# A change to a kernel

A Trainium2 kernel in raw Bass. Each change is traced through the code before it is run; then its result is given, and at the end why.

## The inputs

From the reference program:

~~~python
kernel_name = 'mk_seq_preln_d1_jaxref_r8_23dd58'
~~~

The reference program's inputs, by name, type and shape:

~~~text
L0_attn_hidden: float32 [8, 512, 128]
L0_attn_w_norm_in: float32 [128]
L0_attn_w_in_proj: float32 [128, 1544]
L0_attn_conv_w: float32 [256, 1, 4]
L0_attn_conv_b: float32 [256]
L0_attn_w_dt: float32 [8, 256]
L0_attn_b_dt: float32 [256]
L0_attn_A_log: float32 [8]
L0_attn_D: float32 [8]
L0_attn_w_norm_out: float32 [256]
L0_attn_w_out_proj: float32 [256, 128]
L0_ffn_gate_w: float32 [128, 4]
L0_ffn_gate_b: float32 [4]
L0_ffn_sw1: float32 [2, 128, 512]
L0_ffn_sb1: float32 [2, 512]
L0_ffn_sw2: float32 [2, 512, 128]
L0_ffn_sb2: float32 [2, 128]
L0_ffn_rw1: float32 [4, 128, 512]
L0_ffn_rb1: float32 [4, 512]
L0_ffn_rw2: float32 [4, 512, 128]
L0_ffn_rb2: float32 [4, 128]
~~~

## The kernel

This version passes the check below. Parts that the changes do not touch are left out, as marked.

~~~python
from contextlib import ExitStack
import numpy as np
import concourse.bass as bass
from concourse import mybir
ALU = mybir.AluOpType
ACT = mybir.ActivationFunctionType
AX_X = mybir.AxisListType.X
F32 = mybir.dt.float32
F32R = mybir.dt.float32r
BF16 = mybir.dt.bfloat16
P = 128
NCH = 4
SEQ = NCH * P
DI = 256
NB = DI // P
NH = 8
NP = NH // 2
HD = DI // NH
NS = 64
NG = 6
NE = 4
NF = 4
# ... lines 23 to 26 left out
CHUNKS_FROM = 12
# ... lines 28 to 32 left out
def nth(s, per, k):
    if isinstance(s, int) and s * per + k <= 0:
        return None
    return s * per + k
def is_seq(s, n):
    return isinstance(s, int) and s == n
def build(nc, a, out):
    n_seq = a["hidden"].shape[0]
    x_dram = a["hidden"].rearrange("s (c p) d -> s p c d", p=P)
    out_dram = out.rearrange("s (c p) d -> s p c d", p=P)
    with ExitStack() as ctx:
        def sb(name, shape, dt=F32):
            return ctx.enter_context(nc.sbuf_tensor(name, shape, dt))
        def sem(name):
            return ctx.enter_context(nc.semaphore(name))
        bank = [ctx.enter_context(nc.psum_tensor(f"bank{i}", [P, 512], F32)) for i in range(8)]
        HID = bank[0:2]
# ... lines 50 to 67 stand in the diff
        BT = sb("BT", [P, NP, SEQ])
        CT = sb("CT", [P, NP, SEQ])
        w_raw = CT[:].rearrange("p n t -> p (n t)")[:, 0:1544]
# ... lines 71 to 77 left out
        b2r = cols[:, 26:30]
# ... lines 79 to 101 left out
        def late_part(n):
            used[0] += n
            return late[:, used[0] - n:used[0]]
# ... lines 105 to 120 left out
        cv = sb("cv", [P, NB, SEQ])
        xs = sb("xs", [P, NCH, DI])
        szT = sb("szT", [P, NB, SEQ])
# ... lines 124 to 141 stand in the diff
        sq = sb("sq", [P, NB, SEQ])
# ... lines 143 to 156 left out
        gexp = sb("gexp", [P, NCH, NE])
        gsum = sb("gsum", [P, NCH])
        gw_n = sb("gw_n", [P, NCH, NE])
# ... lines 160 to 171 stand in the diff
        term = late_part(SEQ)
# ... lines 173 to 178 stand in the diff
        cols_psum, cols_set, wdt_col_set, wdtT_psum, wdtT_set = (sem(n) for n in ("cols_psum", "cols_set", "wdt_col_set", "wdtT_psum", "wdtT_set"))
        wdt_psum, wh_set, wdth_set, weights_set = (sem(n) for n in ("wdt_psum", "wh_set", "wdth_set", "weights_set"))
        a_exp_set, a_neg_set, b2_set, w_out_set = (sem(n) for n in ("a_exp_set", "a_neg_set", "b2_set", "w_out_set"))
        gfold_psum, gfold_set, gwh_set, gwl_set = (sem(n) for n in ("gfold_psum", "gfold_set", "gwh_set", "gwl_set"))
# ... lines 183 to 199 left out
        c_ready = sem("c_ready")
        c2_ready = sem("c2_ready")
# ... lines 202 to 207 left out
        dt_log = sem("dt_log")
# ... lines 209 to 222 stand in the diff
        btok_ready = sem("btok_ready")
        g_psum = sem("g_psum")
        mg_ready = sem("mg_ready")
        xw_ready = sem("xw_ready")
        y_psum = sem("y_psum")
        s_psum = sem("s_psum")
        state_step = sem("state_step")
        y_steps = sem("y_steps")
# ... lines 231 to 249 left out
        gate_steps = sem("gate_steps")
# ... lines 251 to 258 stand in the diff
        second_done = sem("second_done")
        shared_ready = sem("shared_ready")
        term_ready = sem("term_ready")
        acc_ready = sem("acc_ready")
        outT_psum = sem("outT_psum")
        out_ready = sem("out_ready")
        out_stored = sem("out_stored")
# ... lines 266 to 268 left out
        def bodies(eng, opening, body):
            opening()
            body(1, 0, None)
            body(2, 1, 0)
            with eng.Fori(3, n_seq - 1) as s:
                body(s, s - 1, s - 2)
            body(n_seq - 1, n_seq - 2, n_seq - 3)
            body(None, n_seq - 1, n_seq - 2)
            body(None, None, n_seq - 1)
# ... lines 278 to 280 left out
        def at(k):
            return slice(k * P, (k + 1) * P)
        @block.sync
        def _(sp_eng):
# ... lines 285 to 297 left out
            for h in range(NH):
                q, b = h % 4, h // 4
# ... lines 300 to 313 stand in the diff
            mm = nc.tensor.matmul
            def split(dst, stat_h, stat_l, mov_h, mov_l):
                mm(dst, stat_h, mov_l, start=True, stop=False)
                mm(dst, stat_l, mov_h, start=False, stop=False)
                return mm(dst, stat_h, mov_h, start=False, stop=True)
            def keep_busy(dst, n):
                for _ in range(n):
                    mm(dst[:], w1h[:, 0, 0:P], w1h[:, 1, :], start=True, stop=True)
            def keep_busy_early(n):
                for _ in range(n):
# ... lines 324 to 330 stand in the diff
                ins.then_inc(hnT_psum, 1)
            def proj(s, j):
                dst = MAIN[j % 4 if j > 1 else 1]
                if j == 1 and is_seq(s, 0):
                    dst = MAIN[0]
# ... lines 336 to 339 left out
                if j == 1 and not is_seq(s, 0):
                    pe.wait_ge(xpad_ready, nth(s, 2, 1))
# ... lines 342 to 348 stand in the diff
                    pe.wait_ge(xpad_ready, nth(s, 2, 2))
# ... lines 350 to 353 left out
                if j >= 10:
                    dst = MAIN[j - 10]
# ... lines 356 to 370 left out
            def x_tokens(s, i):
# ... lines 372 to 374 left out
                for j in range(2):
                    for b in range(NB):
                        ins = nc.tensor.transpose(MAIN[2 + i][:, at(2 * j + b)], yT[:, b, at(2 * i + j)], ident[:])
                ins.then_inc(xtok_psum, 1)
            def lcs(s, prev, older):
                if older is not None:
                    pe.wait_ge(out_ready, nth(older, 1, 1))
# ... lines 382 to 428 stand in the diff
                    for hf in range(2):
                        q = slice(NS * hf, NS * hf + NS)
# ... lines 431 to 443 stand in the diff
                    for n in range(NP):
                        ins = mm(MAIN[1][:, n * 64:(n + 1) * 64], btok[:, at(n)], xw[:, n, :, :].rearrange("p t d -> p (t d)"),
# ... lines 446 to 452 stand in the diff
                        for k in range(2):
                            n = 2 * b + k
                            mm(MAIN[0][64 * k:64 * k + 64, at(b)], state[:, (c - 1) % 2, n, :], CTe[:, n, :], start=True, stop=False)
                    if b == 0:
                        pe.wait_ge(mg_ready, nth(s, 8, 2 * c + 2))
                    for q in range(4):
                        h = 4 * b + q
                        ins = mm(MAIN[0][HD * q:HD * q + HD, at(b)], xs[:, c, h * HD:(h + 1) * HD], mg[:, h % 2, h // 2, :],
                                 start=c == 0, stop=True)
# ... lines 462 to 468 stand in the diff
                if c == NCH - 1:
                    ins.then_inc(ssq_psum, 1)
            def out_projection(s, c):
                if c == 0:
                    pe.wait_ge(mg_ready, nth(s, 8, 8))
# ... lines 474 to 478 left out
            def f_transposes(s, prev):
                for c in range(NCH):
                    pe.wait_ge(fn_ready, nth(prev, 4, c + 1))
                    ins = nc.tensor.transpose(TR[:, at(c)], fn[:, c, :], ident[:])
                ins.then_inc(fT_psum, 1)
            def gate(prev):
                pe.wait_ge(fTl_ready, nth(prev, 1, 1))
                for c in range(NCH):
                    ins = split(TR[:, c * NE:(c + 1) * NE], fTh[:, at(c)], fTl[:, at(c)], gwh[:], gwl[:])
                ins.then_inc(gate_psum, 1)
# ... lines 489 to 506 stand in the diff
                g, k = divmod(b, NF)
# ... lines 508 to 511 left out
                split(HID[b % 2][:], w1h[:, g, at(k)], w1l[:, g, at(k)], fTh[:], fTl[:]).then_inc(hid_psum, 1)
            def second(prev, b):
# ... lines 514 to 525 left out
                if is_seq(prev, 0) and b == 0:
                    pe.wait_ge(w2l_set, NG)
                mm(FOUT[:], w2h[:, g, k, :], act_l[:, r, :], start=begins, stop=False)
# ... lines 529 to 535 stand in the diff
            def fold_weights(g):
# ... lines 537 to 557 left out
            def scan_part(s, prev, older, i):
                if i == 2:
                    proj(s, 2)
                    proj(s, 3)
                if i == 3:
                    proj(s, 4)
                if i == 4:
                    proj(s, 5)
                    proj(s, 6)
                    proj(s, 7)
                if i in (5, 6):
                    proj(s, i + 3)
                    x_tokens(s, i - 5)
                if i == 7:
                    proj(s, 10)
                    proj(s, 11)
                if i in (8, 9):
# ... lines 575 to 593 stand in the diff
                        if c == NCH - 2 and not is_seq(s, n_seq - 1):
                            hn_transposes(s + 1)
            def body(s, prev, older):
                for i in range(NBLK):
                    if s is None and prev is not None and 0 < i <= LATE:
                        keep_busy(MAIN[0], 4)
                    if is_seq(s, 1) and i in (0, 1, 3):
                        keep_busy(FOUT, 4)
# ... lines 602 to 617 stand in the diff
                        first(*new)
                    if prev is not None and i == LATE - 1:
                        f_transposes(s, prev)
                    if old := block_at(i - LAG, prev, older):
                        second(*old)
                if prev is not None:
                    second(prev, NBLK - LATE - 2)
                    second(prev, NBLK - LATE - 1)
                if s is not None:
                    scan_end(s)
# ... lines 628 to 634 left out
            def opening():
# ... lines 636 to 657 left out
                lcs(0, None, None)
# ... lines 659 to 675 stand in the diff
                    if c == 0:
# ... lines 677 to 684 left out
        def _(act):
# ... lines 686 to 719 left out
            def softplus(s):
# ... lines 721 to 723 left out
                nc.scalar.activation(sp[:], sp[:], ACT.Ln, bias=1.0).then_inc(dt_log, 1)
            def gate_exps(prev):
                act.wait_ge(gate_logits, nth(prev, 2, 2))
                nc.scalar.activation(gexp[:], lg[:], ACT.Exp).then_inc(gate_exp, 1)
# ... lines 728 to 741 stand in the diff
                    act.wait_ge(second_done, v)
                nc.scalar.activation(act_h[:, b % RING, :], HID[b % 2][:], ACT.Relu).then_inc(act_h_ready, 1)
            def keep_x1(prev, older):
                if older is not None:
                    act.wait_ge(out_ready, nth(older, 1, 1))
                act.wait_ge(x1_ready, nth(prev, 4, 4))
                nc.scalar.copy(x1_kept[:], x1).then_inc(x1_kept_ready, 1)
            def shared_out(prev):
# ... lines 750 to 752 left out
                nc.scalar.activation(acc, FOUT[:], ACT.Identity, bias=b2sum[:], scale=0.5).then_inc(shared_ready, 1)
# ... lines 754 to 776 stand in the diff
                    act.wait_ge(ssq_psum, v)
                nc.scalar.activation(sq[:, :, at(c)], yT[:, :, at(c)], ACT.Square).then_inc(sq_ready, 1)
            def scan_part(s, i):
                if i == 2:
                    nc.scalar.preload_act_table_set("silu_and_others")
                if i in (3, 4):
                    silu_z(s, i - 3)
                    silu_x(s, i - 3)
                if i == 4:
                    b_copy(s, 0)
                    b_copy(s, 1)
                if i in (5, 6):
                    b_copy(s, i - 3)
                    xs_copy(s, i - 5)
                if i in (7, 8, 9):
                    c_copy(s, i - 6)
                if i == 9:
                    chunk_decays(s)
                if i >= CHUNKS_FROM:
                    c, step = divmod(i - CHUNKS_FROM, 3)
                    if step == 0:
                        decays(s, c)
                    if step == 1:
                        if c > 0:
                            squares(s, c - 1)
                        if c < NCH - 1:
                            growth(s, c + 1)
                        elif not is_seq(s, n_seq - 1):
                            x_copy(s + 1, 0)
                    if step == 2 and c == NCH - 2 and not is_seq(s, n_seq - 1):
                        hT(s + 1)
            def body(s, prev, older):
# ... lines 809 to 817 stand in the diff
                        keep_x1(prev, older)
                    if new := block_at(i, prev, older):
                        relu(*new)
                    if s is not None and i == 4:
                        nc.scalar.preload_act_table_set("natural_log_exp_and_others")
                        softplus(s)
                    if prev is not None and i == 6:
                        gate_exps(prev)
                    if prev is not None and i == 7 + LATE + LAG:
                        shared_out(prev)
                if s is not None:
                    scan_end(s)
# ... lines 830 to 892 left out
        def _(dve):
# ... lines 894 to 964 left out
            def dt_decay(s):
                dve.wait_ge(dt_log, nth(s, 1, 1))
                v_.tensor_tensor(dtv[:], dtv[:], sp[:], ALU.max).then_inc(dt_steps, 1)
# ... lines 968 to 992 stand in the diff
            def attend(s, c, step):
                if step == 1:
                    for hf in range(2):
                        dve.wait_ge(g_psum, nth(s, 8, 2 * c + hf + 1))
# ... lines 997 to 1009 stand in the diff
                        dve.wait_ge(s_psum, nth(s, 3, c + 1))
                        own = MAIN[1][:, 0:256].rearrange("p (n d) -> p n d", n=NP)
# ... lines 1012 to 1057 left out
            def logits(prev):
# ... lines 1059 to 1061 left out
                dve.wait_ge(gate_logits, nth(prev, 2, 1))
# ... lines 1063 to 1069 stand in the diff
                v_.reciprocal(gsum[:], gsum[:]).then_inc(gate_steps, 1)
                step(2)
                v_.tensor_tensor(gw_n[:], gexp[:], gsum[:].unsqueeze(2).to_broadcast([P, NCH, NE]), ALU.mult).then_inc(gate_steps, 1)
# ... lines 1073 to 1078 left out
                v_.tensor_tensor(level[:].rearrange("p c e j -> p c (e j)"), level[:].rearrange("p c e j -> p c (e j)"),
                                 lower[:].rearrange("p e j -> p (e j)").unsqueeze(1).to_broadcast([P, NCH, NE * NE]),
                                 ALU.mult).then_inc(gate_steps, 1)
                step(6)
                v_.tensor_tensor(above[:], above[:], level[:], ALU.max).then_inc(gate_steps, 1)
# ... lines 1084 to 1096 stand in the diff
                v_.scalar_tensor_tensor(act_l[:, r, :], HID[b % 2][:], 0.0, f(act_h[:, r, :]), ALU.max, ALU.subtract)\
# ... lines 1098 to 1107 stand in the diff
                if (v := nth(prev, 16, 0)) is not None:
                    dve.wait_ge(out_stored, v)
                v_.tensor_tensor(out_t.rearrange("p c d -> p (c d)"), TR[:], x1_kept[:].rearrange("p c d -> p (c d)"), ALU.add)\
                    .then_inc(out_ready, 1)
            def scan_part(s, i):
                last = is_seq(s, n_seq - 1)
                if i == 7:
# ... lines 1115 to 1124 stand in the diff
                    attend(s, *divmod(i - CHUNKS_FROM, 3))
                if i == 15 and not last:
                    norm1(s + 1)
                if i == 18 and not last:
                    norm1_apply(s + 1)
            def body(s, prev, older):
# ... lines 1131 to 1174 left out
            def opening():
# ... lines 1176 to 1196 left out
                dt_decay(0)
# ... lines 1198 to 1206 stand in the diff
                for i in range(CHUNKS_FROM, NBLK):
                    c, step = divmod(i - CHUNKS_FROM, 3)
# ... lines 1209 to 1222 left out
        def _(pool):
# ... lines 1224 to 1232 left out
            def opening():
                for t, v in ((ident, 0.0), (half, -0.5), (state, 0.0)):
                    g.memset(t[:], v).then_inc(zeros_set, 1)
                g.memset(xpad[:, :, 0:TAPS - 1], 0.0).then_inc(zeros_set, 1)
# ... lines 1237 to 1264 stand in the diff
                        weigh(0, c)
                        if c > 0:
                            grown(0, c)
                    if i == 16:
                        rsqrt1(1)
                    if step == 2 and c < NCH - 1:
                        w2_low(2 * c)
                        w2_low(2 * c + 1)
                rsqrt_y(0)
# ... lines 1274 to 1279 left out
            def grown(s, c):
                pool.wait_ge(grow_ready, nth(s, 3, c))
                if c == 1:
                    pool.wait_ge(c_ready, nth(s, 1, 1))
# ... lines 1284 to 1290 stand in the diff
                        pool.wait_ge(xs_ready, nth(s, 2, 2))
                    pool.wait_ge(decay_ready, nth(s, 8, 2 * c + hf + 1))
                    if c < NCH - 1:
# ... lines 1294 to 1303 stand in the diff
                if e == 0:
# ... lines 1305 to 1307 left out
                g.tensor_tensor(acc, acc, term, ALU.add).then_inc(acc_ready, 1)
            def body(s, prev, older):
                last = is_seq(s, n_seq - 1)
                if prev is not None:
                    rsqrt2(prev)
                if older is not None:
                    add_term(older, 3)
                for i in range(CHUNKS_FROM, NBLK):
                    c, step = divmod(i - CHUNKS_FROM, 3)
                    if s is not None and step == 0:
                        weigh(s, c)
                        if c > 0:
                            grown(s, c)
                    if s is not None and i == 16 and not last:
                        rsqrt1(s + 1)
                    if prev is not None and i in (15 + LAG, 19 + LAG):
                        add_term(prev, (i - 15 - LAG) // 4)
                if prev is not None:
                    add_term(prev, 2)
                if s is not None:
                    rsqrt_y(s)
# ... lines 1329 to 1331 left out
def kernel(**inputs):
# ... lines 1333 to 1337 left out
    for name in ["L0_attn_" + n for n in _INS] + ["L0_ffn_" + n for n in _FFN]:
        v = np.ascontiguousarray(inputs[name])
        arrays[name + "_dram"] = v
        args[name.split("_", 2)[2]] = nc.dram_tensor(name + "_dram", v.shape, _mybir.dt.from_np(v.dtype), kind="ExternalInput").ap()
    out = nc.dram_tensor("out_dram", inputs["L0_attn_hidden"].shape, _mybir.dt.float32, kind="ExternalOutput").ap()
# ... lines 1343 to 1345 left out
~~~

## The check

Each version is built for the chip and then run in the instruction-level simulator with its race detector on. The run must end, and the outputs must be finite and agree with the reference within bounds. A version can fail by a data race, a semaphore race, a deadlock, NaN or inf, wrong values, a read of memory that it has not written, or a refusal by the build. The simulator fills memory that was never written with NaN and refuses most reads of bytes that still belong to an earlier tile. The race detector takes semaphore waits and drains, with what follows from them, as order. Queue order serves between TensorE's matmuls and transposes, except in the row-tile case below; on another engine it does not order a compute instruction's write after an earlier compute instruction's read, whatever the distance. It also counts as data races, when nothing orders them, two engines on one PSUM bank and 32-partition quadrant, reads included; two matmuls from different row tiles of one tiling mode into one bank and quadrant; and two Pool instructions in which different Q7 cores both read or both write the same 16 partitions, the cores being counted from each operand's start partition. A wait on an engine's compute instruction covers its earlier compute instructions. Most reads of SBUF or PSUM bytes last written under another tensor's name are refused, padding included.

## Change 1, to the kernel above

~~~diff
--- before.py
+++ after.py
@@ -50,18 +50,13 @@
         FOUT = bank[2]
         TR = bank[3]
         MAIN = bank[4:8]
-        TR_BF = TR[:, 0:256].bitcast(BF16)
-        B2_BF = MAIN[2][:, 0:256].bitcast(BF16)
+        lc_dram = nc.dram_tensor("lc_rows", [P, P], F32, kind="Internal").ap()
+        gk_dram = nc.dram_tensor("gk_rows", [P, P], F32, kind="Internal").ap()
         ident = sb("ident", [P, P])
-        ident_bf = sb("ident_bf", [P, P], BF16)
         ones = sb("ones", [P, P])
         center = sb("center", [P, P])
         upto = sb("upto", [P, P])
         turn = sb("turn", [P, 2])
-        pick_head = sb("pick_head", [3 * NH, NH, P], BF16)
-        pick_expert = sb("pick_expert", [3 * NE, NE, P], BF16)
-        one_head = sb("one_head", [3 * NH, NH])
-        one_expert = sb("one_expert", [3 * NE, NE])
         lower = sb("lower", [P, NE, NE])
         carrier = sb("carrier", [P, RING + 1])
         half = sb("half", [P, 8])
@@ -124,18 +119,14 @@
         dtv = sb("dtv", [P, NCH, DI])
         sp = sb("sp", [P, NCH, DI])
         dsum = sb("dsum", [P, NCH * NH])
-        dta = sb("dta", [P, NCH * NH])
+        dta = sb("dta", [P, (NCH - 1) * NH + 32])
         lneg = sb("lneg", [P, NCH, NH])
-        tdx = sb("tdx", [P, NCH, NP])
-        rem1 = sb("rem1", [P, NCH, NH])
-        rem2 = sb("rem2", [P, NCH, NH])
-        lparts = sb("lparts", [P, NCH, 3, NH], BF16)
-        lT = sb("lT", [3 * NH, SEQ], BF16)
+        lcsT = sb("lcsT", [P, P])
         btok = sb("btok", [P, NP * P])
-        decay = sb("decay", [P, 2, NP, P])
+        seg = sb("seg", [P, 2, NH, P])
         mg = sb("mg", [P, 2, NP, P])
         xw = sb("xw", [P, NP, 2, HD])
-        grow = sb("grow", [P, NP, P])
+        grow = sb("grow", [P, 2, NP, P])
         CTe = sb("CTe", [P, NP, P])
         state = sb("state", [P, 2, NP, 2 * HD])
         state_m = sb("state_m", [P, NP, 2 * HD])
@@ -160,12 +151,9 @@
         above = sb("above", [P, NCH, NE, NE])
         level = sb("level", [P, NCH, NE, NE])
         rank = sb("rank", [P, NCH * NE])
-        kept = sb("kept", [P, NCH, NE])
-        grem1 = sb("grem1", [P, NCH, NE])
-        grem2 = sb("grem2", [P, NCH, NE])
-        gparts = sb("gparts", [P, NCH, 3, NE], BF16)
-        gT = sb("gT", [3 * NE, SEQ], BF16)
-        wbc = late_part(NE * SEQ).rearrange("p (e t) -> p e t", e=NE)
+        kept = sb("kept", [P, (NCH - 1) * NE + 32])
+        gT = sb("gT", [P, P])
+        wbc = late_part(NE * SEQ).rearrange("p (c e t) -> p c e t", c=NCH, e=NE)
         act_h = sb("act_h", [P, RING, SEQ], F32R)
         act_l = sb("act_l", [P, RING, SEQ], F32R)
         acc = late_part(SEQ)
@@ -173,6 +161,8 @@
         out_t = late_part(NCH * P).rearrange("p (c d) -> p c d", c=NCH)
         def f(ap):
             return ap.bitcast(F32)
+        def decay(c):
+            return seg[:, c % 2].rearrange("p (n t) l -> p t n l", t=2)
         rows_in, wn_in_in, win_in, wdt_in, small_in, d_in = (sem(n) for n in ("rows_in", "wn_in_in", "win_in", "wdt_in", "small_in", "d_in"))
         bdt_in, alog_in, conv_in, wf1_in, wf2_in = (sem(n) for n in ("bdt_in", "alog_in", "conv_in", "wf1_in", "wf2_in"))
         zeros_set, tables_set = sem("zeros_set"), sem("tables_set")
@@ -209,14 +199,11 @@
         dt_steps = sem("dt_steps")
         lcs_psum = sem("lcs_psum")
         lneg_ready = sem("lneg_ready")
-        tdx_ready = sem("tdx_ready")
-        grow_psum = sem("grow_psum")
         grow_ready = sem("grow_ready")
         cte_ready = sem("cte_ready")
-        lpart_steps = sem("lpart_steps")
-        lT_psum = sem("lT_psum")
         lT_ready = sem("lT_ready")
-        seg_psum = sem("seg_psum")
+        lc_written = sem("lc_written")
+        seg_in = [sem("seg_even_in"), sem("seg_odd_in")]
         decay_ready = sem("decay_ready")
         decay_masked = sem("decay_masked")
         btok_psum = sem("btok_psum")
@@ -251,8 +238,8 @@
         gate_kept = sem("gate_kept")
         gT_psum = sem("gT_psum")
         gT_ready = sem("gT_ready")
-        wbc_psum = sem("wbc_psum")
-        wbc_ready = sem("wbc_ready")
+        gk_written = sem("gk_written")
+        wbc_in = sem("wbc_in")
         hid_psum = sem("hid_psum")
         act_h_ready = sem("act_h_ready")
         act_l_ready = sem("act_l_ready")
@@ -300,14 +287,50 @@
                 sp_eng.dma_start(d_col[q * HD:(q + 1) * HD, b:b + 1], a["D"][h:h + 1].partition_broadcast(HD)).then_inc(d_in, 16)
             def opening():
                 body(0, None, None)
+            def segments(s, c):
+                sp_eng.dma_start(seg[:, c % 2].rearrange("p h l -> p (h l)"),
+                                 lc_dram[32 * c:32 * c + NH, :].rearrange("h l -> (h l)").partition_broadcast(P)).then_inc(seg_in[c % 2], 16)
             def body(s, prev, older):
+                if older is not None:
+                    sp_eng.wait_ge(out_ready, nth(older, 1, 1))
+                    sp_eng.dma_start(out_dram[older], out_t).then_inc(out_stored, 16)
+                if s is not None:
+                    if (v := nth(s, 32, 0)) is not None:
+                        sp_eng.wait_ge(seg_in[0], v)
+                        sp_eng.wait_ge(seg_in[1], v)
+                    sp_eng.wait_ge(lT_ready, nth(s, 1, 1))
+                    sp_eng.dma_start(lc_dram, lcsT[:]).then_inc(lc_written, 16)
+                    if (v := nth(s, 8, 0)) is not None:
+                        sp_eng.wait_ge(mg_ready, v)
+                        sp_eng.wait_ge(xw_ready, nth(s, 6, 0))
+                    sp_eng.wait_ge(lc_written, nth(s, 16, 16))
+                    segments(s, 0)
+                    segments(s, 1)
+                if prev is not None:
+                    if (v := nth(prev, 16, 0)) is not None:
+                        sp_eng.wait_ge(wbc_in, v)
+                    sp_eng.wait_ge(gT_ready, nth(prev, 1, 1))
+                    sp_eng.dma_start(gk_dram, gT[:]).then_inc(gk_written, 16)
                 if s is not None and not is_seq(s, n_seq - 1):
                     sp_eng.wait_ge(xr_ready, nth(s, 4, 4))
                     sp_eng.dma_start(x_in[:], x_dram[s + 1]).then_inc(x_loaded, 16)
-                if older is not None:
-                    sp_eng.wait_ge(out_ready, nth(older, 1, 1))
-                    sp_eng.dma_start(out_dram[older], out_t).then_inc(out_stored, 16)
-            bodies(sp_eng, opening, body)
+                if prev is not None:
+                    if (v := nth(prev, 4, 0)) is not None:
+                        sp_eng.wait_ge(term_ready, v)
+                    sp_eng.wait_ge(gk_written, nth(prev, 16, 16))
+                    sp_eng.dma_start(wbc.rearrange("p c e t -> p c (e t)"),
+                                     gk_dram.rearrange("(c q) t -> c q t", c=NCH)[:, 0:NE, :].rearrange("c e t -> c (e t)").partition_broadcast(P))\
+                        .then_inc(wbc_in, 16)
+                if s is not None:
+                    for c in (2, 3):
+                        sp_eng.wait_ge(mg_ready, nth(s, 8, 2 * c - 2))
+                        sp_eng.wait_ge(xw_ready, nth(s, 6, 2 * c - 2))
+                        segments(s, c)
+            opening()
+            for s in range(1, n_seq):
+                body(s, s - 1, s - 2 if s > 1 else None)
+            body(None, n_seq - 1, n_seq - 2)
+            body(None, None, n_seq - 1)
             sp_eng.wait_ge(out_stored, 16 * n_seq)
         @block.tensor
         def _(pe):
@@ -324,7 +347,7 @@
                     mm(FOUT[:, 0:P], ident[:], ident[:], start=True, stop=True)
             def hn_transposes(s):
                 if (v := nth(s, 3, 0)) is not None:
-                    pe.wait_ge(grow_ready, v)
+                    pe.wait_ge(btok_ready, v)
                 for c in range(NCH):
                     pe.wait_ge(hn_ready, nth(s, 4, c + 1))
                     ins = nc.tensor.transpose(TR[:, at(c)], hn[:, c, :], ident[:])
@@ -342,7 +365,7 @@
                 if j == 4 and (v := nth(s, 8, 0)) is not None:
                     pe.wait_ge(y_steps, v)
                 if j == 0 and (v := nth(s, 8, 0)) is not None:
-                    pe.wait_ge(decay_ready, v)
+                    pe.wait_ge(state_step, v)
                 if j == 2 and (v := nth(s, 4, 0)) is not None:
                     pe.wait_ge(x1_ready, v)
                 if j in (4, 5):
@@ -382,47 +405,30 @@
                 elif prev is not None:
                     pe.wait_ge(gate_logits, nth(prev, 2, 2))
                 if is_seq(s, 0):
-                    pe.wait_ge(tables_set, 13)
+                    pe.wait_ge(tables_set, 4)
                 pe.wait_ge(dt_steps, nth(s, 3, 3))
                 sums = FOUT if is_seq(s, 0) else TR
-                mm(sums[:, 0:32], upto[:], dta[:], start=True, stop=True)
-                mm(sums[:, 32:64], ones[:], dta[:], start=True, stop=True).then_inc(lcs_psum, 1)
-            def l_transposes(s):
-                pe.wait_ge(tdx_ready, nth(s, 2, 2))
-                pe.wait_ge(lpart_steps, nth(s, 5, 5))
-                if is_seq(s, 0):
-                    pe.wait_ge(gfold_set, 1)
-                for c in range(NCH):
-                    ins = nc.tensor.transpose(TR_BF[0:3 * NH, at(c)], lparts[:, c, :, :].rearrange("p a h -> p (a h)"), ident_bf[:])
-                ins.then_inc(lT_psum, 1)
-            def segments(s, c):
-                for hf in range(2):
-                    dst = MAIN[hf]
-                    if c == 0 and hf == 0:
-                        pe.wait_ge(lT_ready, nth(s, 1, 1))
-                        pe.wait_ge(c_ready, nth(s, 1, 1))
-                        pe.wait_ge(c2_ready, nth(s, 3, 1))
-                    if c > 0 and hf == 0:
-                        pe.wait_ge(y_steps, nth(s, 8, 2 * c))
-                    if c > 0 and hf == 1:
-                        pe.wait_ge(state_step, nth(s, 8, (2, 5, 8)[c - 1]))
-                    for n in range(NP):
-                        ins = mm(dst[:, at(n)], pick_head[:, 2 * n + hf, :], lT[:, at(c)], start=True, stop=True)
-                    ins.then_inc(seg_psum, 1)
+                mm(sums[:, 0:32], upto[:], dta[:, 0:32], start=True, stop=True)
+                for c in range(NCH):
+                    ins = mm(sums[32 * c:32 * c + 32, P:2 * P], dta[:, c * NH:c * NH + 32], upto[:], start=True, stop=True)
+                ins.then_inc(lcs_psum, 1)
             def b_tokens(s, c):
                 if c == 0:
-                    pe.wait_ge(lT_ready, nth(s, 1, 1))
+                    pe.wait_ge(lneg_ready, nth(s, 1, 1))
                     pe.wait_ge(b_ready, nth(s, 4, 4))
+                    if is_seq(s, 0):
+                        pe.wait_ge(gfold_set, 1)
                 else:
-                    pe.wait_ge(grow_ready, nth(s, 3, c))
+                    pe.wait_ge(btok_ready, nth(s, 3, c))
                 for n in range(NP):
                     ins = nc.tensor.transpose(TR[:, at(n)], BT[:, n, at(c)], ident[:])
                 ins.then_inc(btok_psum, 1)
             def gram(s, c, prev):
                 if c == 0:
+                    pe.wait_ge(c_ready, nth(s, 1, 1))
                     pe.wait_ge(c2_ready, nth(s, 3, 3))
                     if prev is not None:
-                        pe.wait_ge(wbc_ready, nth(prev, 4, 4))
+                        pe.wait_ge(gT_ready, nth(prev, 1, 1))
                 else:
                     pe.wait_ge(mg_ready, nth(s, 8, 2 * c))
                 for n in range(NP):
@@ -431,13 +437,9 @@
                         ins = mm(MAIN[2 + hf][:, at(n)], BT[q, n, at(c)], CT[q, n, at(c)], start=True, stop=True)
                         if n == NP - 1:
                             ins.then_inc(g_psum, 1)
-            def growth_rows(s, c):
-                pe.wait_ge(btok_ready, nth(s, 3, c))
-                for n in range(NP):
-                    ins = mm(TR[:, at(n)], pick_head[:].rearrange("r h l -> r (h l)")[:, 2 * n * P + NS:2 * n * P + NS + P], lT[:, at(c)], start=True, stop=True)
-                ins.then_inc(grow_psum, 1)
             def y_product(s, c):
-                pe.wait_ge(decay_ready, nth(s, 8, 2 * c + 2))
+                if c > 0:
+                    pe.wait_ge(state_step, nth(s, 8, (2, 5, 8)[c - 1]))
                 if c < NCH - 1:
                     pe.wait_ge(btok_ready, nth(s, 3, c + 1))
                     pe.wait_ge(xw_ready, nth(s, 6, 2 * c + 2))
@@ -446,7 +448,7 @@
                                  start=True, stop=True)
                     ins.then_inc(s_psum, 1)
                 if c > 0:
-                    pe.wait_ge(state_step, nth(s, 8, (2, 5, 8)[c - 1]))
+                    pe.wait_ge(y_steps, nth(s, 8, 2 * c))
                     pe.wait_ge(cte_ready, nth(s, 3, c))
                 for b in range(NB):
                     if c > 0:
@@ -462,7 +464,7 @@
                 ins.then_inc(y_psum, 1)
             def sum_squares(s, c):
                 if c == 0 and is_seq(s, n_seq - 1):
-                    pe.wait_ge(grow_ready, nth(s, 3, 3))
+                    pe.wait_ge(btok_ready, nth(s, 3, 3))
                 pe.wait_ge(sq_ready, nth(s, 4, c + 1))
                 for b in range(NB):
                     ins = mm(TR[:, c:c + 1], sq[:, b, at(c)], ones[:, 0:1], start=(b == 0), stop=(b == NB - 1))
@@ -489,18 +491,10 @@
             def g_transposes(s, prev):
                 if s is not None:
                     pe.wait_ge(c2_ready, nth(s, 3, 2))
-                pe.wait_ge(gate_steps, nth(prev, 13, 13))
-                for c in range(NCH):
-                    ins = nc.tensor.transpose(B2_BF[0:3 * NE, at(c)], gparts[:, c, :, :].rearrange("p a h -> p (a h)"), ident_bf[:])
+                pe.wait_ge(gate_kept, nth(prev, 1, 1))
+                for c in range(NCH):
+                    ins = mm(MAIN[2][32 * c:32 * c + 32, 0:P], kept[:, c * NE:c * NE + 32], ident[:], start=True, stop=True)
                 ins.then_inc(gT_psum, 1)
-            def weight_rows(s, prev, e):
-                if e == 0:
-                    pe.wait_ge(gT_ready, nth(prev, 1, 1))
-                if e == 0 and s is not None:
-                    pe.wait_ge(c2_ready, nth(s, 3, 3))
-                if e >= 2:
-                    pe.wait_ge(wbc_ready, nth(prev, 4, e - 1))
-                mm(MAIN[3 - e % 2][:], pick_expert[:, e, :], gT[:], start=True, stop=True).then_inc(wbc_psum, 1)
             def first(prev, b):
                 if is_seq(prev, 0) and b == 0:
                     pe.wait_ge(w1l_set, NG)
@@ -529,7 +523,7 @@
                 mm(FOUT[:], w2l[:, g, k, :], act_h[:, r, :], start=False, stop=False)
                 mm(FOUT[:], w2h[:, g, k, :], act_h[:, r, :], start=False, stop=ends).then_inc(second_done, 1)
             def fold_gate():
-                pe.wait_ge(tables_set, 5)
+                pe.wait_ge(tables_set, 4)
                 pe.wait_ge(small_in, 3 * 16)
                 pe.wait_ge(hTl_ready, 1)
                 mm(TR[:, 0:NE], center[:], gw[:], start=True, stop=True).then_inc(gfold_psum, 1)
@@ -575,19 +569,13 @@
                     proj(s, i + 4)
                 if i == 9:
                     lcs(s, prev, older)
-                if i == 10:
-                    l_transposes(s)
                 if i >= CHUNKS_FROM:
                     c, step = divmod(i - CHUNKS_FROM, 3)
-                    if step == 0:
-                        segments(s, c)
-                        if c < NCH - 1:
-                            b_tokens(s, c)
+                    if step == 0 and c < NCH - 1:
+                        b_tokens(s, c)
                     if step == 1:
                         gram(s, c, prev)
-                        if c < NCH - 1:
-                            growth_rows(s, c + 1)
-                        elif not is_seq(s, n_seq - 1):
+                        if c == NCH - 1 and not is_seq(s, n_seq - 1):
                             proj(s + 1, 0)
                     if step == 2:
                         y_product(s, c)
@@ -602,16 +590,11 @@
                     if prev is not None:
                         if i == 5:
                             gate(prev)
-                    if s is not None and i != CHUNKS_FROM:
+                    if s is not None:
                         scan_part(s, prev, older, i)
                     if prev is not None:
                         if i == 10:
                             g_transposes(s, prev)
-                        if i in (11, 12):
-                            weight_rows(s, prev, 2 * i - 22)
-                            weight_rows(s, prev, 2 * i - 21)
-                    if s is not None and i == CHUNKS_FROM:
-                        scan_part(s, prev, older, i)
                     if older is not None and i == 7:
                         out_transposes(prev, older)
                     if new := block_at(i, prev, older):
@@ -659,17 +642,13 @@
                 proj(0, 10)
                 proj(0, 11)
                 proj(0, 12)
-                l_transposes(0)
                 proj(0, 13)
                 for c in range(NCH):
-                    segments(0, c)
                     if c < NCH - 1:
                         b_tokens(0, c)
                     gram(0, c, None)
                     fold_weights((1, 3, 4, 5)[c])
-                    if c < NCH - 1:
-                        growth_rows(0, c + 1)
-                    else:
+                    if c == NCH - 1:
                         proj(1, 0)
                     fold_bias((1, 2, 4, 5)[c])
                     y_product(0, c)
@@ -728,14 +707,10 @@
             def chunk_decays(s):
                 act.wait_ge(lcs_psum, nth(s, 1, 1))
                 sums = FOUT if is_seq(s, 0) else TR
+                if (v := nth(s, 16, 0)) is not None:
+                    act.wait_ge(lc_written, v)
+                nc.scalar.copy(lcsT[:], sums[:, P:2 * P]).then_inc(lT_ready, 1)
                 nc.scalar.mul(lneg[:].rearrange("p c h -> p (c h)"), sums[:, 0:32], -1.0).then_inc(lneg_ready, 1)
-                tot = sums[:, 32:64].rearrange("p (c n t) -> p c n t", n=NP, t=2)
-                for t in range(2):
-                    q = slice(64 * t, 64 * t + 64)
-                    nc.scalar.activation(tdx[q, :, :], tot[q, :, :, t], ACT.Exp).then_inc(tdx_ready, 1)
-            def weight_copy(prev, e):
-                act.wait_ge(wbc_psum, nth(prev, 4, e + 1))
-                nc.scalar.copy(wbc[:, e, :], MAIN[3 - e % 2][:]).then_inc(wbc_ready, 1)
             def relu(prev, b):
                 act.wait_ge(hid_psum, nth(prev, NBLK, b + 1))
                 if (v := nth(prev, NBLK, b + 1 - RING)) is not None:
@@ -754,23 +729,27 @@
             def decays(s, c):
                 if c == 0:
                     act.wait_ge(lneg_ready, nth(s, 1, 1))
+                act.wait_ge(seg_in[c % 2], nth(s, 32, 16 * (c // 2) + 16))
+                if c > 0:
+                    act.wait_ge(grow_ready, nth(s, 3, c))
                 for hf in range(2):
-                    act.wait_ge(seg_psum, nth(s, 8, 2 * c + hf + 1))
-                    if hf == 0 and (v := nth(s, 8, 2 * c)) is not None:
-                        act.wait_ge(mg_ready, v)
-                    if c > 0 and hf == 0:
-                        act.wait_ge(xw_ready, nth(s, 6, 2 * c))
                     for n in range(NP):
-                        ins = nc.scalar.activation(decay[:, hf, n, :], MAIN[hf][:, at(n)], ACT.Exp, bias=lneg[:, c, 2 * n + hf:2 * n + hf + 1])
+                        ins = nc.scalar.activation(decay(c)[:, hf, n, :], decay(c)[:, hf, n, :], ACT.Exp,
+                                                   bias=lneg[:, c, 2 * n + hf:2 * n + hf + 1])
                     ins.then_inc(decay_ready, 1)
                 if c < NCH - 1:
                     act.wait_ge(btok_psum, nth(s, 3, c + 1))
                     nc.scalar.copy(btok[:], TR[:]).then_inc(btok_ready, 1)
             def growth(s, c):
-                act.wait_ge(grow_psum, nth(s, 3, c))
+                act.wait_ge(seg_in[c % 2], nth(s, 32, 16 * (c // 2) + 16))
                 if (v := nth(s, 3, c - 1)) is not None:
                     act.wait_ge(cte_ready, v)
-                nc.scalar.activation(grow[:].rearrange("p n l -> p (n l)"), TR[:], ACT.Exp).then_inc(grow_ready, 1)
+                if (v := nth(s, 8, 3 if c == 3 else 0)) is not None:
+                    act.wait_ge(state_step, v)
+                for t in range(2):
+                    q = slice(NS * t, NS * t + NS)
+                    ins = nc.scalar.activation(grow[q, c % 2], decay(c)[q, t], ACT.Exp)
+                ins.then_inc(grow_ready, 1)
             def squares(s, c):
                 act.wait_ge(yz_ready, nth(s, 4, c + 1))
                 if c == 0 and (v := nth(s, 1, 0)) is not None:
@@ -809,9 +788,6 @@
                 for i in range(NBLK):
                     if prev is not None and i == LATE - 1:
                         fT(prev)
-                    if prev is not None and i in (11, 12):
-                        weight_copy(prev, 2 * i - 22)
-                        weight_copy(prev, 2 * i - 21)
                     if s is not None:
                         scan_part(s, i)
                     if prev is not None and i == 9:
@@ -968,25 +944,8 @@
                 dve.wait_ge(dt_steps, nth(s, 3, 1))
                 v_.tensor_reduce(dsum[:], dtv[:].rearrange("p c (h d) -> p (c h) d", d=HD), AX_X, ALU.add).then_inc(dt_steps, 1)
                 dve.wait_ge(dt_steps, nth(s, 3, 2))
-                v_.tensor_tensor(dta[:].rearrange("p (c h) -> p c h", h=NH), dsum[:].rearrange("p (c h) -> p c h", h=NH),
+                v_.tensor_tensor(dta[:, 0:NCH * NH].rearrange("p (c h) -> p c h", h=NH), dsum[:].rearrange("p (c h) -> p c h", h=NH),
                                  a_neg[:].unsqueeze(1).to_broadcast([P, NCH, NH]), ALU.mult).then_inc(dt_steps, 1)
-            def three_parts(src, parts, r1, r2, steps, s, per, first):
-                v_.tensor_copy(parts[:, :, 0, :], src).then_inc(steps, 1)
-                dve.wait_ge(steps, nth(s, per, first + 1))
-                v_.tensor_tensor(r1[:], src, parts[:, :, 0, :], ALU.subtract).then_inc(steps, 1)
-                dve.wait_ge(steps, nth(s, per, first + 2))
-                v_.tensor_copy(parts[:, :, 1, :], r1[:]).then_inc(steps, 1)
-                dve.wait_ge(steps, nth(s, per, first + 3))
-                v_.tensor_tensor(r2[:], r1[:], parts[:, :, 1, :], ALU.subtract).then_inc(steps, 1)
-                dve.wait_ge(steps, nth(s, per, first + 4))
-                v_.tensor_copy(parts[:, :, 2, :], r2[:]).then_inc(steps, 1)
-            def l_parts(s):
-                dve.wait_ge(tdx_ready, nth(s, 2, 2))
-                sums = FOUT if is_seq(s, 0) else TR
-                three_parts(sums[:, 0:32].rearrange("p (c h) -> p c h", h=NH), lparts, rem1, rem2, lpart_steps, s, 5, 0)
-            def lT_copy(s):
-                dve.wait_ge(lT_psum, nth(s, 1, 1))
-                v_.tensor_copy(lT[:], TR_BF[0:3 * NH, :]).then_inc(lT_ready, 1)
             def c_copy(s, b):
                 dve.wait_ge(proj_psum, made(s, b + 10))
                 v_.tensor_copy(CT[:, b, :], MAIN[b][:]).then_inc(c_ready, 1)
@@ -997,13 +956,14 @@
                         dve.wait_ge(decay_masked, nth(s, 8, 2 * c + hf + 1))
                         if hf == 0 and (v := nth(s, 4, c)) is not None:
                             dve.wait_ge(y_psum, v)
-                        v_.tensor_tensor(mg[:, hf, :, :].rearrange("p n l -> p (n l)"), MAIN[2 + hf][:],
-                                         decay[:, hf, :, :].rearrange("p n l -> p (n l)"), ALU.mult).then_inc(mg_ready, 1)
+                        v_.tensor_tensor(mg[:, hf], MAIN[2 + hf][:].rearrange("p (n l) -> p n l", n=NP), decay(c)[:, hf], ALU.mult)\
+                            .then_inc(mg_ready, 1)
                 if step == 2:
                     if c < NCH - 1:
                         first = (0, 2, 5)[c]
                         if c > 0:
-                            v_.tensor_tensor(state_m[:], state[:, (c - 1) % 2], tdx[:, c, :].unsqueeze(2).to_broadcast([P, NP, 2 * HD]),
+                            dve.wait_ge(grow_ready, nth(s, 3, c))
+                            v_.tensor_tensor(state_m[:], state[:, (c - 1) % 2], grow[:, c % 2, :, P - 1:P].to_broadcast([P, NP, 2 * HD]),
                                              ALU.mult).then_inc(state_step, 1)
                             dve.wait_ge(state_step, nth(s, 8, first + 1))
                             first += 1
@@ -1063,7 +1023,7 @@
                 v_.tensor_tensor(lg[:], raw, gmax[:].unsqueeze(2).to_broadcast([P, NCH, NE]), ALU.subtract).then_inc(gate_logits, 1)
             def top_two(prev):
                 def step(k):
-                    dve.wait_ge(gate_steps, nth(prev, 13, k))
+                    dve.wait_ge(gate_steps, nth(prev, 8, k))
                 dve.wait_ge(gate_exp, nth(prev, 1, 1))
                 v_.tensor_reduce(gsum[:], gexp[:], AX_X, ALU.add).then_inc(gate_steps, 1)
                 step(1)
@@ -1084,13 +1044,13 @@
                 step(7)
                 v_.tensor_reduce(rank[:], above[:].rearrange("p c e j -> p (c e) j"), AX_X, ALU.add).then_inc(gate_steps, 1)
                 step(8)
-                v_.scalar_tensor_tensor(kept[:].rearrange("p c e -> p (c e)"), rank[:], 1.5, gw_n[:].rearrange("p c e -> p (c e)"),
+                v_.scalar_tensor_tensor(kept[:, 0:NCH * NE], rank[:], 1.5, gw_n[:].rearrange("p c e -> p (c e)"),
                                         ALU.is_lt, ALU.mult).then_inc(gate_kept, 1)
-                dve.wait_ge(gate_kept, nth(prev, 1, 1))
-                three_parts(kept[:], gparts, grem1, grem2, gate_steps, prev, 13, 8)
             def gT_copy(prev):
                 dve.wait_ge(gT_psum, nth(prev, 1, 1))
-                v_.tensor_copy(gT[:], B2_BF[0:3 * NE, :]).then_inc(gT_ready, 1)
+                if (v := nth(prev, 16, 0)) is not None:
+                    dve.wait_ge(gk_written, v)
+                v_.tensor_copy(gT[:], MAIN[2][:, 0:P]).then_inc(gT_ready, 1)
             def act_low(prev, b):
                 r = b % RING
                 dve.wait_ge(act_h_ready, nth(prev, NBLK, b + 1))
@@ -1098,10 +1058,11 @@
                     .then_inc(act_l_ready, 1)
             def routed_out(prev, e):
                 dve.wait_ge(second_done, nth(prev, NBLK, 12 + 4 * e))
-                dve.wait_ge(wbc_ready, nth(prev, 4, 4))
+                dve.wait_ge(wbc_in, nth(prev, 16, 16))
                 if (v := nth(prev, 4, e)) is not None:
                     dve.wait_ge(acc_ready, v)
-                v_.scalar_tensor_tensor(term, FOUT[:], b2r[:, e:e + 1], wbc[:, e, :], ALU.add, ALU.mult).then_inc(term_ready, 1)
+                v_.scalar_tensor_tensor(term.rearrange("p (c t) -> p c t", c=NCH), FOUT[:].rearrange("p (c t) -> p c t", c=NCH),
+                                        b2r[:, e:e + 1], wbc[:, :, e, :], ALU.add, ALU.mult).then_inc(term_ready, 1)
             def store(prev):
                 dve.wait_ge(x1_kept_ready, nth(prev, 1, 1))
                 dve.wait_ge(outT_psum, nth(prev, 1, 1))
@@ -1115,10 +1076,6 @@
                     c_copy(s, 0)
                 if i == 6:
                     dt_decay(s)
-                if i == 9:
-                    l_parts(s)
-                if i == 10:
-                    lT_copy(s)
                 if i == 11:
                     residual(s)
                 if i >= CHUNKS_FROM:
@@ -1198,9 +1155,7 @@
                 xs_copy(0, 0)
                 xs_copy(0, 1)
                 gate_sums()
-                l_parts(0)
                 c_copy(0, 0)
-                lT_copy(0)
                 residual(0)
                 split_small()
                 dve.wait_ge(d_in, 8 * 16)
@@ -1237,28 +1192,16 @@
                 pool.wait_ge(zeros_set, 4)
                 g.affine_select(out=ident[:], in_=ident[:], pattern=[[-1, P]], compare_op=ALU.not_equal, fill=1.0, base=0,
                                 channel_multiplier=1).then_inc(tables_set, 1)
-                for t, v in ((ident_bf, 0.0), (ones, 1.0), (upto, 1.0), (turn, 0.0), (one_head, 0.0),
-                             (one_expert, 0.0), (lower, 1.0), (center, -1.0 / P)):
-                    g.memset(t[:], v).then_inc(zeros_set, 1)
+                for t, v in ((ones[:], 1.0), (upto[:], 1.0), (turn[:], 0.0), (lower[:], 1.0), (center[:], -1.0 / P), (dta[:, NCH * NH:], 0.0), (kept[:, NCH * NE:], 0.0)):
+                    g.memset(t, v).then_inc(zeros_set, 1)
                 rsqrt1(0)
-                pool.wait_ge(zeros_set, 12)
-                g.affine_select(out=ident_bf[:], in_=ident_bf[:], pattern=[[-1, P]], compare_op=ALU.not_equal, fill=1.0, base=0,
-                                channel_multiplier=1).then_inc(tables_set, 1)
+                pool.wait_ge(zeros_set, 11)
                 g.affine_select(out=upto[:], in_=upto[:], pattern=[[1, P]], compare_op=ALU.is_ge, fill=0.0, base=0,
                                 channel_multiplier=-1).then_inc(tables_set, 1)
                 g.affine_select(out=lower[:], in_=lower[:], pattern=[[1, NE], [-1, NE]], compare_op=ALU.is_gt, fill=0.0, base=0,
                                 channel_multiplier=0).then_inc(tables_set, 1)
                 g.affine_select(out=center[:], in_=center[:], pattern=[[-1, P]], compare_op=ALU.not_equal, fill=1.0 - 1.0 / P, base=0,
                                 channel_multiplier=1).then_inc(tables_set, 1)
-                k = 5
-                for t, n in ((one_head, NH), (one_expert, NE)):
-                    for part in range(3):
-                        g.affine_select(out=t[:], in_=t[:], pattern=[[-1, n]], compare_op=ALU.not_equal, fill=1.0,
-                                        base=-part * n, channel_multiplier=1).then_inc(tables_set, 1)
-                        k += 1
-                        pool.wait_ge(tables_set, k)
-                g.tensor_copy(pick_head[:], one_head[:].unsqueeze(2).to_broadcast([3 * NH, NH, P])).then_inc(tables_set, 1)
-                g.tensor_copy(pick_expert[:], one_expert[:].unsqueeze(2).to_broadcast([3 * NE, NE, P])).then_inc(tables_set, 1)
                 for i in range(CHUNKS_FROM, NBLK):
                     c, step = divmod(i - CHUNKS_FROM, 3)
                     if step == 0:
@@ -1284,7 +1227,7 @@
                     pool.wait_ge(c2_ready, nth(s, 3, 3))
                 if (v := nth(s, 4, c)) is not None:
                     pool.wait_ge(y_psum, v)
-                g.tensor_tensor(CTe[:], CT[:, :, at(c)], grow[:], ALU.mult).then_inc(cte_ready, 1)
+                g.tensor_tensor(CTe[:], CT[:, :, at(c)], grow[:, c % 2], ALU.mult).then_inc(cte_ready, 1)
             def weigh(s, c):
                 for hf in range(2):
                     if c == 0 and hf == 0:
@@ -1294,10 +1237,10 @@
                         if hf == 0 and (v := nth(s, 3, c)) is not None:
                             pool.wait_ge(s_psum, v)
                         g.tensor_tensor(xw[:, :, hf, :], xs[:, c, :].rearrange("p (n t d) -> p n t d", n=NP, t=2)[:, :, hf, :],
-                                        decay[:, hf, :, P - 1:P].to_broadcast([P, NP, HD]), ALU.mult).then_inc(xw_ready, 1)
+                                        decay(c)[:, hf, :, P - 1:P].to_broadcast([P, NP, HD]), ALU.mult).then_inc(xw_ready, 1)
                     else:
                         g.tensor_tensor(turn[:, hf:hf + 1], xs[:, c, 0:1], half[:, 0:1], ALU.mult)
-                    g.affine_select(out=decay[:, hf, :, 0:P - 1], in_=decay[:, hf, :, 0:P - 1], pattern=[[0, NP], [1, P - 1]],
+                    g.affine_select(out=decay(c)[:, hf, :, 0:P - 1], in_=decay(c)[:, hf, :, 0:P - 1], pattern=[[0, NP], [1, P - 1]],
                                     compare_op=ALU.is_ge, fill=0.0, base=0, channel_multiplier=-1).then_inc(decay_masked, 1)
             def add_term(prev, e):
                 pool.wait_ge(term_ready, nth(prev, 4, e + 1))
~~~

### Trace

1. The hunks, in order.
 - Buffers: `lc_dram` and `gk_dram` are new DRAM tensors. `ident_bf`, `pick_*`, `one_*`, `tdx`, the three-part buffers and `lT` go. `dta` widens to 56 columns and `kept` to 44. `lcsT`, `seg[P,2,8,128]` and a doubled `grow` appear; `gT` is fp32; `wbc` is reordered to (c e t).
 - Semaphores: seven go; `lc_written`, `seg_in[2]`, `gk_written` and `wbc_in` come.
 - SP: unrolled body with six DMAs more per sequence.
 - PE: `lcs` rewritten; `l_transposes`, `segments`, `growth_rows`, `weight_rows` removed; waits moved.
 - ACT: `lcsT` copy, in-place `decays`, `growth` from `seg`; `weight_copy` removed.
 - DVE: splits removed; `grow` supplies the state decay; `gate_steps` per 13 becomes 8.
 - Pool: seven memsets, tables_set total 4.

2. Space. Added bytes per partition: 8192+2048+512+224+176+512 = 11664. Removed: `decay` 4096, `grow` 2048, `pick_head` 2048, `pick_expert` 1024, `lT` 1024, old `gT` 1024, and over 1000 in small ones, so above 12200. The total shrinks. Semaphores fall by two.

3. Values of `lcs`. Slice `dta[:, c*NH:c*NH+32]` for c=3 is 24:56, inside 56. Columns 32:56 come from the Pool memset. Output row 32c+h, column l is the sum of dta[k, 8c+h] over k<=l, the cumulative sum the old matmul gave. Output partitions 0/32/64/96 with M=32 are legal column tiles. All 128 rows of `sums[:, P:2P]` are written, so the `lcsT` copy reads no unwritten byte. Each `start=True` clears bits, not data, as the Trainium skill's PSUM page states, so columns 0:32 survive.

4. Are the padding zeros ordered? zeros_set: 4 early memsets plus 7 gives 11, and Pool waits for 11 before upto, lower and center. tables_set reaches 1+3 = 4; `lcs` at sequence 0 and `fold_gate` wait for 4. That orders the memsets of `dta` and `kept` before PE. Waits on these two semaphores in omitted lines cannot be checked.

5. DRAM round trip. `segments` reads `lc_dram[32c:32c+8]` after `lc_written >= 16s+16`, the full increment. Rewriting at s first waits both seg_in at 32s. At s=1 that is 32, both DMAs of each parity at s=0. `lcsT` is overwritten only after `lc_written >= 16s`. Two DMAs on one seg_in in flight? `segments(s,2)` follows `mg_ready` 8s+2, which follows `decays(s,0)`, which waited 32s+16. Never two.

6. Slot reuse in `seg`. Chunk 2 into slot 0 waits mg_ready 8s+2 and xw_ready 6s+2: both halves of chunk 0. The mask is covered because mg waits `decay_masked`. Chunk 3 waits 4 and 4, chunk 1. Sequence s+1 waits 8(s+1) and 6(s+1). Chunk 3 has no xw, but its mask precedes mg. `growth(c)` reads the raw rows before in-place `decays(c)`, which waits `grow_ready` 3s+c. Each closes.

7. `grow` slots. growth(s,1) and (s,2) wait state_step 8s and cte 3s, 3s+1. growth(s,3) overwrites slot 1 of chunk 1: it waits cte 3s+2 and state_step 8s+3. Chunk 0 gives 2 steps, and the `state_m` read of chunk 1 is step 3. Closed. Indexing: partitions 64t:64t+64 take head 2n+t, as `growth_rows` did, and column P-1 is the total that `tdx` held.

8. PSUM banks. `b_tokens(s,0)` overwrites TR after `lneg_ready`; ACT issues the `lcsT` copy earlier and the wait covers it. Later chunks wait `btok_ready`; so do `hn_transposes` at 3s and the last `sum_squares`. In the opening FOUT is read by the same two ACT instructions. MAIN[1]: y_product(c>0) waits state_step 2, 5, 8, the DVE reads of the previous product; chunk 0 sits behind gram's c2_ready 3. MAIN[0]: c_ready in gram, then y_steps 2c. `proj(s+1,0)` into MAIN[1] waits state_step 8(s+1), the chunk 2 read. No bank is left open.

9. Gate path. `kept` slice c=3 is 12:44, inside 44. MAIN[2] is taken after c2_ready 2, or in the tail after `gate_kept`, which DVE issues after its last read of that bank. `gram` chunk 0 waits `gT_ready`. `gT` rewrite waits gk_written 16·prev. Step counts: three_parts began at offset 8, so per 8 is right. The `wbc` DMA reads rows 32c..32c+3 as (e t), matching `wbc[:, :, e, :]`. Reuse waits term_ready 4·prev, all four earlier reads.

10. Could `wbc`'s first DMA hit bytes of `late` still used in the opening? It follows `gT_ready(0)`, hence the gate of sequence 0, whose inputs need `rsqrt2(0)` on Pool and `gate_exp` on ACT, both after the openings. The overlay's lines are omitted, but those chains cover the engines.

11. SP in-order waits, body(s), among others: out_ready(older), lT_ready(s), gT_ready(prev), xr_ready(s), term_ready(4·prev), mg_ready chunks 0 and 1. They come at about i=7, 9, 10, 11, earlier, 13 and 16 on the engines. Does any need a later SP DMA? out_ready(older) needs the wbc of older, issued a body ago. gram(s,0) needs gT_ready, not wbc. growth(s,2) needs segments(s,2), needing only chunk 0. At body(0) nothing but lT, xr, mg and xw is waited on. In the tail gT_ready needs no segment. No cycle.

12. Waits lost with removed blocks. DVE lost `tdx_ready`; the next `dta` write follows g_psum of the same sequence, past PE's `lcs`. ACT's next `lneg` write follows lcs_psum(s+1), after PE waited on mg, which follows the last bias read. `btok` rewrite follows btok_psum, after PE's earlier product. ACT's former mg/xw waits now arrive through seg_in.

13. Operand legality: DMAs touch only SBUF and DRAM without cast, as HWDGE requires; Pool reads no PSUM. Masked entries are filled by `affine_select`, so large exponentials above the diagonal stay out.

14. Weighing. No fault followed from a printed line. The riskiest new access is the DMA refill of `seg` under in-place decays, closed by `sp_eng.wait_ge(mg_ready, nth(s, 8, 2 * c - 2))` with its xw_ready companion. Residual doubt sits in the omitted waits on tables_set and zeros_set and in the `late` overlay. The forecast is a pass.

Verdict before the run: it passes the check (chance of passing: 84 in 100).

### Result

The version passed the check. It also gave the right result on a Trainium2 chip.

## Why change 1 passed

A near version failed with a data race:

~~~text
RaceCondition: Single-core race (core 0)
WRITE(seg) without proper synchronization with prior op READ(seg) which is Activation instruction #48, but this WRITE is only synchronized with Activation instructions through #35.
Prior Instruction I-3000 : ACT Activation wait:S[seg_odd_in]>=16 out=[dt.float32@grow_set+512:[[1024, 64], [1, 512]]] in=[dt.float32@seg_set+1024:[[2048, 64], [256, 4], [1, 128]], 0, 1, 0] func=ActivationFunctionType.Exp 
Current Instruction I-3006 : ACT Activation wait:S[seg_odd_in]>=16 out=[dt.float32@seg_set+1024:[[2048, 128], [1, 128]]] in=[dt.float32@seg_set+1024:[[2048, 128], [1, 128]], dt.float32@lneg_set+8:[[32, 128], [1, 1]], 1, 0] func=ActivationFunctionType.Exp 
~~~

From that version to this one:

~~~diff
--- before.py
+++ after.py
@@ -327,5 +327,9 @@
                         sp_eng.wait_ge(xw_ready, nth(s, 6, 2 * c - 2))
                         segments(s, c)
-            bodies(sp_eng, opening, body)
+            opening()
+            for s in range(1, n_seq):
+                body(s, s - 1, s - 2 if s > 1 else None)
+            body(None, n_seq - 1, n_seq - 2)
+            body(None, None, n_seq - 1)
             sp_eng.wait_ge(out_stored, 16 * n_seq)
         @block.tensor
@@ -727,4 +731,6 @@
                     act.wait_ge(lneg_ready, nth(s, 1, 1))
                 act.wait_ge(seg_in[c % 2], nth(s, 32, 16 * (c // 2) + 16))
+                if c > 0:
+                    act.wait_ge(grow_ready, nth(s, 3, c))
                 for hf in range(2):
                     for n in range(NP):
~~~

The easiest place to break is the in-place exponent. `growth(s, c)` reads the raw rows with `nc.scalar.activation(grow[q, c % 2], decay(c)[q, t], ACT.Exp)`, and `decays(s, c)`, on the same ScalarE, then overwrites those bytes. What orders the pair is `act.wait_ge(grow_ready, nth(s, 3, c))`, under `if c > 0`. The increment sits on the second of growth's two activations, and a wait on an engine's compute instruction covers its earlier compute instructions. Chunk 0 has no growth call, so it needs no such wait.

The near version lacks that wait. Its message fits chunk 1 of sequence 0. The prior read covers 64 partitions of `seg_set+1024` (slot 1, every second head) and writes `grow_set+512` (slot 1). The current write covers `seg_set+1024`, head 0, with bias `lneg_set+8`, which is chunk 1, head 0. ScalarE was synchronized only through #35, while the read is #48. Both carry `S[seg_odd_in]>=16`, which orders them after the DMA but not against each other.

The deciding rule is the check's: on a compute engine other than TensorE, queue order does not order a write after an earlier read. The message agrees. The skill pages call ScalarE's queue strict FIFO; the near version on a chip is not run. The SP unrolling, the other differing hunk, does not touch this pair.

The trace in hindsight. Step 6 decided it: in-place `decays(c)` "waits grow_ready 3s+c". Step 14 ranked the DMA refill as riskier.

False steps:
- Step 1, "six DMAs more per sequence": seven, namely one `lc_dram` write, four segments, one `gk_dram` write and one `wbc` load.
- Step 2, "The total shrinks": the new `grow` is 4096 bytes, so additions are 13712 against 12496 removed, unpadded; it grows by 1216.
- Step 11, "nothing but lT, xr, mg and xw": `body(0)` also waits on `lc_written`, at 16.

Step 10, the block timing in step 11, DVE's order in the tail in step 9 and part of step 8's opening order rest on left-out lines. The pass settles, for the simulator, the doubts on `tables_set`, `zeros_set` and the `late` overlay; the chip run shows only a right result.

To carry over, when a change makes a ScalarE activation overwrite in place a buffer that an earlier ScalarE activation also reads, find the wait or the explicit drain that covers that reader, directly or through other engines; under this check a shared DMA wait and queue order do not order the pair.
